# A change to a kernel

A Trainium2 kernel in raw Bass. Each change is traced through the code before it is run; then its result is given, and at the end why.

## The inputs

The reference program's inputs, by name, type and shape:

~~~text
x: float32 [4, 512, 512]
ctx_2048: float32 [4, 1024, 512]
g_xattn: float32 [1]
g_ffn: float32 [1]
L0_xattn_wq: float32 [512, 512]
L0_xattn_bq: float32 [512]
L0_xattn_wkv: float32 [1024, 512]
L0_xattn_bkv: float32 [1024]
L0_xattn_wp: float32 [512, 512]
L0_xattn_bp: float32 [512]
L0_ffn_gate_w: float32 [512, 1536]
L0_ffn_up_w: float32 [512, 1536]
L0_ffn_down_w: float32 [1536, 512]
L0_ffn_gate_scale: float32 [1536]
L0_ffn_up_scale: float32 [1536]
L0_ffn_down_scale: float32 [512]
~~~

## The kernel

This version passes the check below. Parts that the changes do not touch are left out, as marked.

~~~python
from contextlib import ExitStack
import numpy as np
import concourse.bass as bass
from concourse import mybir
ALU = mybir.AluOpType
ACT = mybir.ActivationFunctionType
AX = mybir.AxisListType
F32 = mybir.dt.float32
F16 = mybir.dt.float16
BF16 = mybir.dt.bfloat16
U16 = mybir.dt.uint16
P = 128
B, N, C = 4, 512, 512
M = 1024
H, DH = 16, 32
F = 1536
HG = P // DH
G = H // HG
CT, NT, MT, FT = C // P, N // P, M // P, F // P
# ... lines 20 to 28 left out
EARLY_V = ["V0", "V1", "V2"]
A_SEQ0 = (K_SEQ0 + TURNED + EARLY_V + [f"Q{c}" for c in range(CT)]
          + [f"V{m}" for m in range(len(EARLY_V), MT)])
A_BANK = {n: HEAD_RING[k % 6] for k, n in enumerate(A_SEQ0[:-MT + len(EARLY_V)])}
A_BANK.update({f"V{m}": FREE_RING[m % 4] for m in range(len(EARLY_V), MT)})
# ... lines 34 to 43 left out
D_BANK.update({n: FREE_RING[k % 4] for k, n in enumerate(WIDE)})
D_BANK_LAST = {n: k % 8 for k, n in enumerate(D_SEQ_LAST)}
def quads(g, a=0, b=2 * NT):
    return [("Q", g, i) for i in range(a, b)]
def pairs(g, a=0, b=4 * NT):
    return [("P", g, i) for i in range(a, b)]
PARTS = 2 * NT
DIFFS = [("D", g, i) for g in range(G) for i in range(PARTS)]
def rest(n):
    return [("R",) + DIFFS[n][1:]] + DIFFS[n + 1:n + 2]
STEPS0 = {"V3": [DIFFS[:1], rest(0)], "V4": [rest(1), rest(2)], "V5": [rest(3), rest(4)],
          "V6": [rest(5), rest(6), rest(7)], "V7": [[], [("S", 0, 0)], rest(8)]}
LEAD0 = rest(9)
# ... lines 57 to 63 stand in the diff
K_STEPS = {f"K{n}": [s] for n, s in zip(range(2, 8), quads(0, 0, 6))}
GU_LIST = quads(0, 6, 8) + quads(1, 0, 1) + [("S", 0, 0)] + quads(1, 1) + quads(2, 0, 1)
GU_STEPS = {f"GU{2 * i}": [s] for i, s in enumerate(GU_LIST)}
DOWN_BESIDE = (2, 8)
DOWN_LIST = [("S", 1, 0)] + quads(2, 1)
DOWN_STEPS = {f"DOWN{t}": DOWN_LIST[2 * t:2 * t + 2] for t in range(NT)}
UNIT_STEPS = {u: [s] for u, s in enumerate([("S", 2, 0)] + pairs(3), 1)}
UNIT_STEPS[4 * NT + 3] = [("S", 3, 0)]
UNIT_LISTS = [UNIT_LIST0] + [[s for u in sorted(UNIT_STEPS) for s in UNIT_STEPS[u]]] * (B - 1)
AHEAD_UNITS = ((3, 5, 7, 18, 20) + tuple(range(22, 30)), tuple(range(1, 6)) + tuple(range(8, 25)))
AHEAD = {**K_STEPS, **GU_STEPS, **DOWN_STEPS}
STREAM0 = [s for n in A_SEQ0 for part in STEPS0.get(n, []) for s in part] + LEAD0 + UNIT_LIST0
assert [s for s in STREAM0 if s[0] == "D"] == DIFFS
STREAM0 = [s for s in STREAM0 if s[0] in "RSW"]
STREAM = [s for n in WIDE for s in AHEAD.get(n, [])] + [s for u in range(G * MT) for s in UNIT_STEPS.get(u, [])]
FULLS, FULL_AT, FREE_BEFORE, FREE_AFTER, PREVIOUS = 0, {}, {}, {}, {}
_frees, _before = 0, None
for _b in range(B):
    for _s in (STREAM0 if _b == 0 else STREAM):
        FULLS += _s[0] != "W"
        FULL_AT[_b, _s], FREE_BEFORE[_b, _s], PREVIOUS[_b, _s] = FULLS, _frees, _before
        _frees += {"Q": 2, "P": 1, "R": 1, "S": 0, "W": 0}[_s[0]]
        FREE_AFTER[_b, _s] = _frees
        _before = (_b, _s)
REDUCES = 4 * NT
assert _frees == G * PARTS + (B - 1) * G * REDUCES
UNITS = G * MT
P_SLOTS = 8
ADDED, ADDED_LAST = (0, 2, 4, 6), (0, 1, 2, 3, 4, 5)
POOL_ADDS = (G - 1) * len(ADDED) * HG
# ... lines 94 to 107 stand in the diff
DVE_LOW = 2 * CT
DVE_WQ = DVE_LOW + 14
DVE_WP = DVE_WQ
DVE_SETUP = DVE_WP + 18
def a_count(name):
    return A_SEQ0.index(name) + 1
def a_free_count(name):
    return sum(n[0] not in "SX" for n in A_SEQ0[:A_SEQ0.index(name) + 1])
def hi_count(b, name):
    return b * len(HI_SEQ) + (HI_SEQ0 if b == 0 else HI_SEQ).index(name) + 1
def by_dve(name):
    return name[:2] not in ("OQ", "GU", "SX", "XT")
D_FREES = sum(map(by_dve, D_SEQ))
# ... lines 121 to 124 left out
def d_free_count(b, name):
    seq = d_seq(b)
    return b * D_FREES + sum(map(by_dve, seq[:seq.index(name) + 1]))
# ... lines 128 to 139 left out
def added(b, u):
    g, t = divmod(u, MT)
    return b > 0 and t in (ADDED if g < G - 1 else ADDED_LAST)
def pool_adds(b, u, j):
    g, t = divmod(u, MT)
    return (b - 1) * POOL_ADDS + (g * len(ADDED) + ADDED.index(t)) * HG + j + 1
def dve_adds(b, u, j):
    return (b - 1) * DVE_ADDS + ADDED_LAST.index(u % MT) * HG + j + 1
# ... lines 148 to 153 left out
def pair_count(b, u, j):
    return b * 2 * UNITS + 2 * u + j // 2 + 1
class Steps:
    def __init__(self, eng, sem):
        self.eng, self.sem, self.n = eng, sem, 0
    def mark(self, ins):
        ins.then_inc(self.sem, 1)
        self.n += 1
        return self.n
    def wait(self, n):
        self.eng.wait_ge(self.sem, n)
def build(nc, ctxT, x, wq, wkvT, wp, gate_w, up_w, down_w, bqT, bkT, bv, bp, gsT, usT, ds,
          g_x, g_f, out):
    with ExitStack() as ctx:
        def sb(name, shape, dt=F32):
            return ctx.enter_context(nc.sbuf_tensor(name, shape, dt))
        def sem(name):
            return ctx.enter_context(nc.semaphore(name))
# ... lines 172 to 189 left out
        bq_c = sb("bq_c", [P, CT])
        bk_c = sb("bk_c", [P, CT])
        gs_c = sb("gs_c", [P, FT])
        us_c = sb("us_c", [P, FT])
        g_c = sb("g_c", [P, 2])
        tg_c = sb("tg_c", [P, 2])
        sw_q = sb("sw_q", [P, CT])
        sw_p = sb("sw_p", [P, CT])
        small = sb("small", [P, 64])
        minus = sb("minus", [P, 64], F16)
        sx_in = sb("sx_in", [P, NT])
        table = sb("table", [P, 1])
        cf = sb("cf", [P, CT, CTX_CHUNK])
# ... lines 203 to 212 stand in the diff
        xs = sb("xs", [P, NT, C])
        xq = sb("xq", [P, NT, C], BF16)
        crow = sb("crow", [HG, 2, N], F16)
        mx = sb("mx", [P, 2, NT, 2, HG])
        cm = sb("cm", [P, NT, HG])
        st6 = sb("st6", [P, NT, 6])
        mv = sb("mv", [P, NT, 2])
        rstd = sb("rstd", [P, NT])
        am = sb("am", [P, NT])
        sx = sb("sx", [P, NT])
        rs = sb("rs", [P, NT])
        rden = sb("rden", [P, NT, H])
        diag = cf[:, :, :].rearrange("p c m -> p (c m)")
# ... lines 226 to 245 left out
        down = acc[:, 0:2, :]
        kept = (r1[:, 10:12, :], fus)
        f2 = r1[:, :, :].rearrange("p a n -> p (a n)").bitcast(F16).rearrange(
            "p (s t n) -> p s t n", s=2, t=FT)
        wst = w_up[:, :, :].rearrange("p c f -> p (c f)").bitcast(F32)[:, 0:CT * C].rearrange("p (t c) -> p t c", t=CT)
        wrows = w_down[:, 0:CT, :].bitcast(BF16)
        wdiag = w_down[:, CT:CT + 2, :].rearrange("p a n -> p (a n)").bitcast(F32)
        wkst = vv[:, :, :].rearrange("p (c a) n -> p c (a n)", c=CT)
        cst = r1[:, 0:8, :].rearrange("p (c a) n -> p c (a n)", c=CT)
        gates_in = sem("gates_in")
        biases_in, minus_in, wq_turned = sem("biases_in"), sem("minus_in"), sem("wq_turned")
        consts_in, wq_in, wp_in, wv_in = sem("consts_in"), sem("wq_in"), sem("wp_in"), sem("wv_in")
        wk_in = [sem(f"wk_in{c}") for c in range(CT)]
        c0_in, c0_in_last, ctx0_low = [sem(f"c0_in{c}") for c in range(CT)], sem("c0_in_last"), sem("ctx0_low")
        rows_ready, wv_low, xr_ready, x_copied = (
# ... lines 261 to 267 stand in the diff
        ctx_hi_done, ctx_ready = sem("ctx_hi_done"), sem("ctx_ready")
        xs_in, xn_ready, x_in, x_biased, stored, x_done = (
            sem("xs_in"), sem("xn_ready"), sem("x_in"), sem("x_biased"), sem("stored"), sem("x_done"))
        a_full, a_free, a_hi, qt_ready = sem("a_full"), sem("a_free"), sem("a_hi"), sem("qt_ready")
        dve_step, var_ready, rstd_ready = sem("dve_step"), sem("var_ready"), sem("rstd_ready")
        xq_ready, diag_ready, oy_ready, oq_ready, oqt_copied, x2_ready = (
            sem("xq_ready"), sem("diag_ready"), sem("oy_ready"), sem("oq_ready"), sem("oqt_copied"), sem("x2_ready"))
        stack_in = [sem("stack_in0"), sem("stack_in1")]
        m_full, m_free, cm_ready, crow_ready = sem("m_full"), sem("m_free"), sem("cm_ready"), sem("crow_ready")
        kdiff_ready, diff_full, diff_kept = sem("kdiff_ready"), sem("diff_full"), sem("diff_kept")
        s_full, exp_done, p_used = sem("s_full"), sem("exp_done"), sem("p_used")
        p_pool, p_dve, acc_read = sem("p_pool"), sem("p_dve"), sem("acc_read")
        o_full, o_out, den_out = sem("o_full"), sem("o_out"), sem("den_out")
        d_full, d_free, x2_hi, silu_done, fu_ready, f_hi, f_ready = (
            sem("d_full"), sem("d_free"), sem("x2_hi"), sem("silu_done"), sem("fu_ready"),
            sem("f_hi"), sem("f_ready"))
# ... lines 284 to 286 left out
        w_steps, w_at = [], {}
        def gate_steps(name, src, dst):
            rows = src.rearrange("(c p) f -> p c f", p=P)
            for c in range(CT):
                for k in range(F // WCH):
                    w_at[name, c, k] = len(w_steps)
                    w_steps.append((rows[:, c, k * WCH:(k + 1) * WCH], dst[:, c, k * WCH:(k + 1) * WCH]))
        def down_steps(tiles):
            rows = down_w.rearrange("(c p) f -> p c f", p=P)
            for c in tiles:
                w_at["down", c] = len(w_steps)
                w_steps.append((rows[:, c, :], w_down[:, c, :]))
# ... lines 299 to 302 left out
        assert len(w_steps) == W_STEPS
        block = ctx.enter_context(nc.Block())
        @block.sync
        def _(sp):
            wkv_rows = wkvT.rearrange("(c p) o -> p c o", p=P)
            for c in range(CT):
                sp.dma_start(wkst[:, c, 0:C], wkv_rows[:, c, 0:C]).then_inc(wk_in[c], 16)
            sp.dma_start(xs[:, :, :], x[0].rearrange("(t p) c -> p t c", p=P)).then_inc(xs_in, 16)
            sp.dma_start(cst[:, :, 512:M], ctxT[0].rearrange("(c p) m -> p c m", p=P)[:, :, 512:M]
                         ).then_inc(c0_in_last, 16)
            sp.dma_start(wst, wq.rearrange("(t p) c -> p t c", p=P)).then_inc(wq_in, 16)
            sp.dma_start(wkst[:, :, C:2 * C], wkv_rows[:, :, C:2 * C]).then_inc(wv_in, 16)
            for dst, src in ((gs_c[:, :], gsT), (us_c[:, :], usT),
# ... lines 316 to 321 stand in the diff
            sp.wait_ge(rows_ready, CT)
            sp.dma_start(wst, wp.rearrange("(t p) c -> p t c", p=P)).then_inc(wp_in, 16)
            def stack(dst_of, sources, g):
                for dst4, src in enumerate(sources):
                    for j in range(HG):
                        sp.dma_start(dst_of[dst4 * DH:(dst4 + 1) * DH, g % 2, j, :],
                                     src[j * DH:(j + 1) * DH, g, :]).then_inc(stack_in[g % 2], 16)
            def shift_row(b, g):
                sp.wait_ge(crow_ready, b * G + g + 1)
                sp.dma_start(qst[96:97, g % 2, :, :], crow[0:HG, g % 2, :]).then_inc(stack_in[g % 2], 16)
            def load_x(b):
                sp.dma_start(xs[:, :, :], x[b].rearrange("(t p) c -> p t c", p=P)).then_inc(xs_in, 16)
            def load_residual(b):
                sp.dma_start(xres[:, :, :], x[b].rearrange("(t p) c -> p t c", p=P)).then_inc(x_in, 16)
            for g in range(2):
                sp.wait_ge(a_free, a_free_count(f"K{2 * g + 1}"))
# ... lines 338 to 354 stand in the diff
                    sp.wait_ge(d_free, d_free_count(b, "K1"))
                    stack(kst, (khi, khi, klo), 0)
                    sp.wait_ge(d_free, d_free_count(b, "K3"))
                    stack(kst, (khi, khi, klo), 1)
                    shift_row(b + 1, 0)
                    sp.wait_ge(fu_ready, (b + 1) * FT)
                    stack(qst, (qhi, qlo, qhi), 1)
                    if b + 2 < B:
                        sp.wait_ge(d_full, d_full_count(b, f"GU{2 * FT - 1}"))
                        load_x(b + 2)
                    shift_row(b + 1, 1)
                rows = out[b].rearrange("(t p) c -> p t c", p=P)
                for t in range(NT):
                    sp.wait_ge(x_done, b * NT + t + 1)
                    sp.dma_start(rows[:, t, :], xres[:, t, :]).then_inc(stored, 16)
                if b < B - 1:
                    sp.wait_ge(stored, (b + 1) * NT * 16)
                    load_residual(b + 1)
            sp.wait_ge(stored, B * NT * 16)
        @block.gpsimd
        def _(pool):
# ... lines 376 to 389 left out
            def chunk_buffer(b, c):
                rows = acc[:, 2:4, :].rearrange("p a (c m) -> p a c m", c=CT)
                return (cf, rows[:, 1], rows[:, 0])[c % CHUNK_BUFFERS[b]]
            def load_ctx(b, c):
                pool.dma_start(chunk_buffer(b, c)[:, :, :], ctxT[b].rearrange("(c p) m -> p c m", p=P)[
                    :, :, c * CTX_CHUNK:(c + 1) * CTX_CHUNK]).then_inc(ctx_in[c % 3], 16)
            def split_ctx(b, c):
                n = (b - 1) * CHUNKS + c + 1
                pool.wait_ge(ctx_in[c % 3], ((b - 1) * len(range(c % 3, CHUNKS, 3)) + c // 3 + 1) * 16)
                cf = chunk_buffer(b, c)
                cols = slice(c * CTX_CHUNK, (c + 1) * CTX_CHUNK)
                nc.gpsimd.tensor_tensor(ctx_hi[:, :, cols], cf[:, :, :],
                                        zero[:, 0:1].unsqueeze(2).broadcast_to([P, CT, CTX_CHUNK]),
                                        ALU.add).then_inc(ctx_hi_done, 1)
                pool.wait_ge(ctx_hi_done, n)
                nc.gpsimd.tensor_tensor(ctx_lo[:, :, cols], cf[:, :, :], ctx_hi[:, :, cols],
                                        ALU.subtract).then_inc(ctx_ready, 1)
                pool.wait_ge(ctx_ready, n)
# ... lines 408 to 436 stand in the diff
                                        ALU.subtract).then_inc(wv_low, 1)
            def residual_bias(b):
                pool.wait_ge(x_in, (b + 1) * 16)
                for t in range(NT):
                    nc.gpsimd.tensor_tensor(xres[:, t, :], xres[:, t, :], bp_bc[:, :], ALU.add).then_inc(x_biased, 1)
            def chunk(b, c):
                split_ctx(b, c)
# ... lines 444 to 467 stand in the diff
                        continue
                    g, t = divmod(u, MT)
                    if u == 0:
                        pool.wait_ge(x_done, b * NT)
                    elif t == ADDED[0]:
                        pool.wait_ge(acc_read, (b - 1) * (G - 1) + g)
                    for j in range(HG):
                        i = u * HG + j
                        pool.wait_ge(exp_done, pair_count(b, u, j))
                        if t != ADDED[0]:
                            pool.wait_ge(p_pool, pool_adds(b, u, j) - HG)
                        other = zero[:, 0:1].broadcast_to([P, N]) if t == ADDED[0] else acc[:, j, :]
                        nc.gpsimd.tensor_tensor(acc[:, j, :], prob[:, i % P_SLOTS, :], other,
                                                ALU.add).then_inc(p_pool, 1)
                    if u == ADDED[2] and b < B - 1:
                        inverse_deviation(variance_of_x(b + 1))
                residual_bias(b)
            for b in range(B):
                if b == 0:
                    first_units()
                else:
                    add_units(b)
                inverse_deviation(variance_of_x2(b))
                ahead = b + 2 < B
                if ahead:
                    pool.wait_ge(d_full, d_full_count(b, "K7"))
# ... lines 494 to 501 stand in the diff
                    if ahead and i in CHUNKS_BY_GATES[b]:
                        chunk(b + 2, CHUNKS_BY_GATES[b].index(i))
                for c in range(len(CHUNKS_BY_GATES[b]) if ahead else CHUNKS, CHUNKS):
                    chunk(b + 2, c)
        @block.scalar
        def _(act):
            for c in range(CT):
                act.dma_start(cst[:, c, 0:512], ctxT[0][c * P:(c + 1) * P, 0:512]).then_inc(c0_in[c], 16)
            act.wait_ge(gates_in, 2 * 16)
            nc.scalar.activation(tg_c[:, :], g_c[:, :], ACT.Tanh).then_inc(act_setup, 1)
            for c in range(CT):
                act.wait_ge(wk_in[c], 16)
# ... lines 514 to 530 left out
            def k_half(full, count, bank_no, n):
                ct, half = divmod(n, 2)
                act.wait_ge(full, count)
                nc.scalar.activation(khi[:, ct, half * 512:(half + 1) * 512], bank(bank_no),
                                     ACT.Identity, bias=bk_c[:, ct:ct + 1]).then_inc(a_hi, 1)
            def first_k_halves(names):
                for name in names:
                    k_half(a_full, a_count(name), A_BANK[name], int(name[1:]))
# ... lines 539 to 552 left out
            x_turned(a_full, a_count, lambda name: A_BANK[name])
# ... lines 554 to 575 left out
            act.wait_ge(act_setup, 1)
            nc.scalar.activation(bp_bc[:, :], bp_bc[:, :], ACT.Copy, scale=tg_c[:, 0:1]).then_inc(act_setup, 1)
            nc.scalar.activation(ds_bc[:, :], ds_bc[:, :], ACT.Copy, scale=tg_c[:, 1:2]).then_inc(act_setup, 1)
            def projection_weights(u):
                if u in WP_ROWS:
                    half = WP_ROWS.index(u)
                    integer_rows(DVE_WP, range(2 * half, 2 * half + 2))
                if ("W", 0, 0) in UNIT_ENDS0.get(u, []):
                    act.wait_ge(pe_setup, 2)
                    for half in range(2):
                        nc.scalar.copy(wpT[:, 2 * half:2 * half + 2, :], bank(step_bank(0, ("W", 0, 0)) + half, dt=BF16).rearrange(
                            "p (c n) -> p c n", c=2)).then_inc(act_setup, 1)
                if ("W", 1, 0) in UNIT_ENDS0.get(u, []):
                    act.wait_ge(pe_setup, 3)
                    nc.scalar.activation(swp_bc[:, :], bank(step_bank(0, ("W", 1, 0))), ACT.Copy,
                                         scale=tg_c[:, 0:1]).then_inc(act_setup, 1)
            act.wait_ge(pool_setup, 3)
            for b in range(B):
                nc.scalar.activation(table[:, :], zero[:, :], ACT.Exp)
                for u in range(UNITS):
                    g, t = divmod(u, MT)
                    if u >= 2:
                        act.wait_ge(p_used, b * UNITS + u - 1)
                    for j in range(0, HG, 2):
                        if u >= 2 and added(b, u - 2):
                            if u - 2 < (G - 1) * MT:
# ... lines 602 to 617 left out
                act.wait_ge(p_used, (b + 1) * UNITS)
# ... lines 619 to 621 left out
                if b < B - 1:
# ... lines 623 to 625 left out
                    act.wait_ge(ctx_ready, (b + 1) * CHUNKS)
# ... lines 627 to 658 left out
                        f_split(i - 1)
                f_split(FT - 1)
        @block.vector
        def _(dve):
            step = Steps(dve, dve_step)
            setup = [0]
            def chain(ins, wait=True):
                ins.then_inc(dve_setup, 1)
                setup[0] += 1
                if wait:
                    dve.wait_ge(dve_setup, setup[0])
            def quantise_weight(dst_scale):
                tiles = range(CT)
# ... lines 672 to 686 stand in the diff
                        n = step.mark(nc.vector.tensor_reduce(am[:, t:t + 1], src[:, t, :], AX.X, ALU.max,
                                                              apply_absolute_value=True))
                    yield
                step.wait(n)
                n = step.mark(nc.vector.tensor_scalar(sx[:, :], am[:, :], 1.0 / 127.0, 1e-8, ALU.mult, ALU.max))
                step.wait(n)
                step.wait(step.mark(nc.vector.reciprocal(rs[:, :], sx[:, :])))
            def scaled(src, tiles):
                return [step.mark(nc.vector.tensor_scalar(src[:, t, :], src[:, t, :], rs[:, t:t + 1], 127.0,
                                                          ALU.mult, ALU.min)) for t in tiles]
            def raised(src, tiles, after):
                for t, n in zip(tiles, after):
                    step.wait(n)
                    yield nc.vector.tensor_scalar(src[:, t, :], src[:, t, :], -127.0, ROUND, ALU.max, ALU.add)
            def moments(src, halves=(range(NT),), after=None):
                for part in halves:
# ... lines 703 to 706 left out
                    yield
# ... lines 708 to 712 left out
                nc.vector.tensor_scalar(mv[:, :, 1], mv[:, :, 1], EPS, None, ALU.add).then_inc(var_ready, 1)
            def normalised(dst, src, tiles=range(NT)):
                return [nc.vector.tensor_scalar(dst[:, t, :], src[:, t, :], mv[:, t, 0:1], rstd[:, t:t + 1],
                                                ALU.subtract, ALU.mult) for t in tiles]
# ... lines 717 to 719 left out
            def scale_diagonals():
                for t in range(NT):
                    nc.vector.tensor_scalar(diag[:, t * P:(t + 1) * P], identf[:, :], sx_in[:, t:t + 1], None,
                                            ALU.mult).then_inc(diag_ready, 1)
            def x_ahead(n):
                halves = (range(0, 2), range(2, NT)) if n == 1 else [range(t, t + 1) for t in range(NT)]
                dve.wait_ge(xs_in, (n + 1) * 16)
                yield from moments(xs, halves)
                yield
                dve.wait_ge(rstd_ready, variance_of_x(n))
                for part in halves:
                    for ins in normalised(xs, xs, part):
                        ins.then_inc(xn_ready, 1)
                    yield
                dve.wait_ge(xn_ready, (n + 1) * NT)
                yield from scales(xs, sx_in, halves)
                ends = {}
                for part in halves:
                    ends.update(zip(part, scaled(xs, part)))
                    yield
                for part in (halves if n == 1 else (range(NT),)):
                    for ins in raised(xs, part, [ends[t] for t in part]):
                        ins.then_inc(xr_ready, 1)
                        if n > 1:
                            yield
                    if n == 1:
                        yield
            def k_low(b, n, bank_no, free):
                ct, half = divmod(n, 2)
                cols = slice(half * 512, (half + 1) * 512)
                dve.wait_ge(a_hi, hi_count(b, f"K{n}"))
                nc.vector.scalar_tensor_tensor(out=klo[:, ct, cols], in0=bank(bank_no),
                                               scalar=bk_c[:, ct:ct + 1], in1=khi[:, ct, cols],
                                               op0=ALU.add, op1=ALU.subtract).then_inc(free, 1)
            def q_scaled(n, src):
                nc.vector.scalar_tensor_tensor(
                    out=qt[:, n % 2, :], in0=src, scalar=sw_q[:, n:n + 1], in1=sx_bc,
                    op0=ALU.mult, op1=ALU.mult).then_inc(qt_ready, 1)
            def q_low(b, n, free):
                dve.wait_ge(a_hi, hi_count(b, f"Q{n}"))
                nc.vector.scalar_tensor_tensor(out=qlo[:, n, :], in0=qt[:, n % 2, :], scalar=bq_c[:, n:n + 1],
                                               in1=qhi[:, n, :], op0=ALU.add, op1=ALU.subtract).then_inc(free, 1)
            def key_difference(g):
                dve.wait_ge(a_hi, hi_count(0, f"K{2 * g + 1}"))
                nc.vector.tensor_tensor_reduce(kdiff[:, g % 2, :], khi[:, g, 0:512], khi[:, g, 512:1024], 0.5, -3.0e38,
                                               ALU.subtract, ALU.max, small[:, 9 + g:10 + g]).then_inc(kdiff_ready, 1)
            def maxima(b, steps):
                for s in steps:
# ... lines 768 to 780 left out
                    if kind == "Q":
                        t, half = divmod(i, 2)
# ... lines 783 to 786 left out
                    elif kind == "R":
                        n = g * PARTS + i
                        dve.wait_ge(diff_kept, n + 1)
                        for k in range(2):
                            j = 2 * (i % 2) + k
                            ins = nc.vector.tensor_tensor_reduce(
                                kept[n % 2][:, k, :], bank(PAIR + k), kept[n % 2][:, k, :], 1.0, -3.0e38, ALU.add,
# ... lines 794 to 800 left out
                    if i == {"Q": 2 * NT, "P": 4 * NT, "R": UNITS}[kind] - 1:
# ... lines 802 to 804 left out
            for c in range(CT):
                dve.wait_ge(split_hi, 2 * c + 1)
                chain(nc.vector.tensor_tensor(wkv_lo[:, c, 0:C], wkst[:, c, 0:C], wkv_hi[:, c, 0:C], ALU.subtract), False)
                dve.wait_ge(split_hi, 2 * c + 2)
                chain(nc.vector.tensor_tensor(ctx_lo[:, c, 0:512], cst[:, c, 0:512], ctx_hi[:, c, 0:512],
                                              ALU.subtract), False)
# ... lines 811 to 833 left out
            first_lows(K_SEQ0[7:])
            whole(wq_parts)
            assert setup[0] == DVE_WQ, setup[0]
            def projection_weights():
                dve.wait_ge(wp_in, 16)
                yield from quantise_weight(sw_p)
                for t in range(CT):
                    chain(nc.vector.tensor_scalar(wdiag[:, t * P:(t + 1) * P], identf[:, :], sw_p[:, t:t + 1], None,
                                                  ALU.mult), False)
                assert setup[0] == DVE_SETUP, setup[0]
            w_next = [0]
            def w_magnitudes():
                k = w_next[0]
# ... lines 847 to 861 stand in the diff
            wp_parts = projection_weights()
            dve.wait_ge(consts_in, 5 * 16)
            for n in range(len(EARLY_V)):
                v_tile(a_full, a_count(f"V{n}"), A_BANK[f"V{n}"], a_free, n)
            key_difference(0)
            dve.wait_ge(x_copied, 1)
            for n in range(CT):
                if n >= 2:
                    dve.wait_ge(a_free, a_free_count(f"Q{n - 2}"))
                dve.wait_ge(a_full, a_count(f"Q{n}"))
                q_scaled(n, bank(A_BANK[f"Q{n}"]))
                if n >= 1:
                    q_low(0, n - 1, a_free)
            q_low(0, CT - 1, a_free)
            key_difference(1)
            for n in range(len(EARLY_V), MT):
# ... lines 878 to 883 stand in the diff
                ahead = x_ahead(b + 1) if not last else None
                for u in range(UNITS):
                    g, t = divmod(u, MT)
                    maxima(b, (UNIT_STEPS if b else UNIT_STEPS0).get(u, []))
                    if b == 0 and u in WP_UNITS:
                        next(wp_parts, None)
                    if not last and u in AHEAD_UNITS[b > 0]:
                        next(ahead, None)
                    if b == 0:
                        maxima(0, UNIT_ENDS0.get(u, []))
                    if g == G - 1 and added(b, u):
                        if t == ADDED_LAST[0]:
                            dve.wait_ge(acc_read, b * (G - 1))
                        for j in range(HG):
                            i = u * HG + j
                            dve.wait_ge(exp_done, pair_count(b, u, j))
                            if t == ADDED_LAST[0]:
                                nc.vector.tensor_copy(acc[:, j, :], prob[:, i % P_SLOTS, :]).then_inc(p_dve, 1)
                            else:
                                dve.wait_ge(p_dve, dve_adds(b, u, j) - HG)
                                nc.vector.tensor_tensor(acc[:, j, :], acc[:, j, :], prob[:, i % P_SLOTS, :],
                                                        ALU.add).then_inc(p_dve, 1)
                    for _ in range(W_UNITS[u] if b == 0 else 0):
                        w_magnitudes()
                if not last:
                    assert next(ahead, "end") == "end"
                def next_v(*tiles):
                    for mt in tiles:
                        if not last:
                            v_tile(d_full, d_full_count(b, f"V{mt}"), d_bank(b, f"V{mt}"), d_free, mt)
# ... lines 914 to 921 left out
                for t in range(NT):
                    name = f"O{t}"
                    dve.wait_ge(d_full, d_full_count(b, name))
                    nc.vector.tensor_tensor(onrm[:, t, :].rearrange("p (h d) -> p h d", h=H),
                                            bank(d_bank(b, name)).rearrange("p (h d) -> p h d", h=H),
                                            rden[:, t, :].unsqueeze(2).broadcast_to([P, H, DH]),
                                            ALU.mult).then_inc(d_free, 1)
# ... lines 929 to 936 left out
                for t in range(NT):
# ... lines 938 to 941 left out
                    nc.vector.scalar_tensor_tensor(out=tmp[:, t % 2, :], in0=bank(d_bank(b, name)),
                                                   scalar=sx[:, t:t + 1], in1=swp_bc[:, :],
                                                   op0=ALU.mult, op1=ALU.mult).then_inc(d_free, 1)
                    dve.wait_ge(d_free, d_free_count(b, name))
                    x1_steps.append(step.mark(nc.vector.tensor_tensor(xres[:, t, :], xres[:, t, :], tmp[:, t % 2, :],
                                                                      ALU.add)))
                whole(moments(xres, after=x1_steps))
                next_v(5, 6)
                dve.wait_ge(rstd_ready, variance_of_x2(b))
                for ins in normalised(x2, xres):
                    ins.then_inc(x2_ready, 1)
                next_v(7)
                for c in range(CT):
                    dve.wait_ge(x2_hi, b * CT + c + 1)
                    nc.vector.tensor_tensor(x2T[:, 1, c, :], bank(d_bank(b, f"X2T{c}")), x2T[:, 0, c, :],
                                            ALU.subtract).then_inc(d_free, 1)
# ... lines 958 to 960 left out
                        name = f"Q{n}"
                        dve.wait_ge(d_full, d_full_count(b, name))
                        if n >= 2:
                            dve.wait_ge(d_free, d_free_count(b, f"Q{n - 2}"))
                        q_scaled(n, bank(d_bank(b, name)))
                        if n >= 1:
                            q_low(b + 1, n - 1, d_free)
                    q_low(b + 1, CT - 1, d_free)
                    for n in range(8):
                        maxima(b + 1, AHEAD.get(f"K{n}", []))
                        k_low(b + 1, n, d_bank(b, f"K{n}"), d_free)
                for i in range(FT):
# ... lines 973 to 980 stand in the diff
                        dve.wait_ge(f_ready, b * FT + i - 1)
                    nc.vector.scalar_tensor_tensor(out=fus[:, i % 2, :], in0=bank(d_bank(b, name)),
                                                   scalar=us_c[:, i:i + 1], in1=tmp[:, i % 2, :],
                                                   op0=ALU.mult, op1=ALU.mult).then_inc(fu_ready, 1)
                if b == 0:
                    dve.wait_ge(w_done, W_STEPS)
                for t in range(NT):
                    name = f"DOWN{t}"
                    if not last:
                        maxima(b + 1, AHEAD.get(name, []))
                    dve.wait_ge(d_full, d_full_count(b, name))
                    if t >= 2:
                        dve.wait_ge(x_done, b * NT + t - 1)
                    nc.vector.tensor_tensor(down[:, t % 2, :], bank(d_bank(b, name)), ds_bc[:, :],
                                            ALU.mult).then_inc(d_free, 1)
                    dve.wait_ge(d_free, d_free_count(b, name))
                    nc.vector.tensor_tensor(xres[:, t, :], xres[:, t, :], down[:, t % 2, :], ALU.add).then_inc(x_done, 1)
        @block.tensor
        def _(pe):
            def turn(out, blocks, last=None):
# ... lines 1001 to 1003 left out
                if last is not None:
# ... lines 1005 to 1011 left out
            def pair(out, terms, last, between=()):
# ... lines 1013 to 1020 left out
                assert not between
# ... lines 1022 to 1026 left out
            def k_product(out, n, full, between=()):
                ct, half = divmod(n, 2)
# ... lines 1029 to 1041 left out
            def difference(s):
# ... lines 1043 to 1052 left out
                else:
                    pe.wait_ge(a_free, a_free_count(f"V{MT - 1}"))
# ... lines 1055 to 1060 left out
            def maxima(b, s):
# ... lines 1062 to 1068 left out
                if before is None:
# ... lines 1070 to 1072 left out
                elif before[1][0] == "W":
                    pe.wait_ge(act_setup, 5 + before[1][1])
# ... lines 1075 to 1079 left out
                if kind == "W" and g == 0:
# ... lines 1081 to 1083 left out
                if kind == "W":
# ... lines 1085 to 1104 left out
                elif kind == "Q":
                    t, half = divmod(i, 2)
# ... lines 1107 to 1115 left out
            def scores(b, u, j):
                g, t = divmod(u, MT)
# ... lines 1118 to 1125 left out
                else:
                    pe.wait_ge(a_free, a_free_count(f"V{MT - 1}"))
# ... lines 1128 to 1131 left out
            def values(b, u):
                g, t = divmod(u, MT)
                if u == 0:
                    pe.wait_ge(m_free, FREE_BEFORE[b, next(s for s in UNIT_LISTS[b] if s[0] in "PRS")])
                    if b == 0:
                        pe.wait_ge(diff_kept, sum(step_bank(0, s) == DIFF for s in DIFFS))
# ... lines 1138 to 1140 left out
                for j in range(HG):
                    h = g * HG + j
                    mm = nc.tensor.matmul(ps[j * DH:(j + 1) * DH, O_BANK, :],
                                          vv[:, t, h * DH:(h + 1) * DH], prob[:, (u * HG + j) % P_SLOTS, :],
                                          start=(t == 0), stop=(t == MT - 1))
                if t == MT - 1:
# ... lines 1147 to 1149 left out
            def sums(b, u):
                if added(b, u):
                    return
                g = u // MT
                for j in range(HG):
                    mm = nc.tensor.matmul(ps[j * DH:(j + 1) * DH, DEN_BANK, :], esel[:, g, :],
                                          prob[:, (u * HG + j) % P_SLOTS, :],
                                          start=(u == (0 if b == 0 else 1)), stop=(u == UNITS - 1))
                mm.then_inc(p_used, 1)
            def totals(b, g):
# ... lines 1160 to 1163 left out
                for j in range(HG):
                    mm = nc.tensor.matmul(ps[j * DH:(j + 1) * DH, DEN_BANK, :], esel[:, g, :], acc[:, j, :],
# ... lines 1166 to 1174 left out
            def k_paced(name, high, low):
                ct, half = divmod(int(name[1:]), 2)
# ... lines 1177 to 1186 left out
                mm.then_inc(a_full, 1)
# ... lines 1188 to 1190 left out
            for k, name in enumerate(K_SEQ0):
# ... lines 1192 to 1196 left out
                else:
                    k_product(bank(A_BANK[name]), int(name[1:]), a_full)
            def first_v(n):
                name = f"V{n}"
                a_wait(name)
                v_product(bank(A_BANK[name]), n, a_full, [lambda part=part: [maxima(0, s) for s in part]
# ... lines 1203 to 1205 left out
            scales_product(bank(A_BANK["SX"]), a_full)
            pe.wait_ge(xq_ready, NT)
            for n in range(CT):
                a_wait(f"XT{n}")
                turn_x(A_BANK[f"XT{n}"], n, a_full)
            pe.wait_ge(wv_low, CT)
            for n in range(len(EARLY_V)):
                if n == len(EARLY_V) - 1:
# ... lines 1214 to 1218 left out
            for n in range(CT):
                a_wait(f"Q{n}")
                q_product(bank(A_BANK[f"Q{n}"]), n, a_full)
            for n in range(len(EARLY_V), MT):
# ... lines 1223 to 1227 left out
            for b in range(B):
                last = b == B - 1
                for u in range(UNITS):
                    g, t = divmod(u, MT)
                    beside = list(UNIT_STEPS.get(u, []) if b else UNIT_ENDS0.get(u, []))
# ... lines 1233 to 1249 left out
                values(b, UNITS - 1)
                if b > 0:
                    totals(b, G - 1)
                sums(b, UNITS - 1)
                for name in d_seq(b):
# ... lines 1255 to 1260 left out
                    if before is None:
# ... lines 1262 to 1270 left out
                    if kind == "V":
                        if n == 0:
                            pe.wait_ge(ctx_ready, (b + 1) * CHUNKS)
# ... lines 1274 to 1306 left out
                    elif kind == "GU":
                        i, k = divmod(n, 2)
                        if n == 0:
                            pe.wait_ge(d_free, d_free_count(b, f"X2T{CT - 1}"))
                        if b == 0 and i % (WCH // P) == 0:
                            pe.wait_ge(w_done, w_at[("gate", "up")[k], CT - 1, i // (WCH // P)] + 1)
# ... lines 1313 to 1316 left out
                    else:
                        for i in range(FT):
                            if ahead and i in DOWN_BESIDE:
                                ahead.pop(0)()
                            if n == 0:
                                if b == 0:
                                    pe.wait_ge(w_done, w_at["down", i] + 1)
# ... lines 1324 to 1362 left out
~~~

## The check

Each version is built for the chip and then run in the instruction-level simulator with its race detector on. The run must end, and the outputs must be finite and agree with the reference within bounds. A version can fail by a data race, a semaphore race, a deadlock, NaN or inf, wrong values, a read of memory that it has not written, or a refusal by the build. The simulator fills memory that was never written with NaN and refuses most reads of bytes that still belong to an earlier tile. The race detector takes semaphore waits and drains, with what follows from them, as order. Queue order serves between TensorE's matmuls and transposes, except in the row-tile case below; on another engine it does not order a compute instruction's write after an earlier compute instruction's read, whatever the distance. It also counts as data races, when nothing orders them, two engines on one PSUM bank and 32-partition quadrant, reads included; two matmuls from different row tiles of one tiling mode into one bank and quadrant; and two Pool instructions in which different Q7 cores both read or both write the same 16 partitions, the cores being counted from each operand's start partition. A wait on an engine's compute instruction covers its earlier compute instructions. Most reads of SBUF or PSUM bytes last written under another tensor's name are refused, padding included.

## Change 1, to the kernel above

~~~diff
--- before.py
+++ after.py
@@ -57,7 +57,7 @@
 _first = 10
 UNIT_STEPS0 = {u: rest(_first + u) if _first + u < len(DIFFS) else [] for u in range(G * MT)}
 UNIT_ENDS0 = {PARTS * g - 1 - _first: [("S", g - 1, 0)] for g in range(2, G + 1)}
-UNIT_ENDS0.update({16: [("W", 0, 0)], 18: [("W", 1, 0)]})
+UNIT_ENDS0.update({8: [("W", 0, 0)], 10: [("W", 1, 0)]})
 UNIT_STEPS0[1] = UNIT_STEPS0[1] + [("K", 2, 0)]
 UNIT_STEPS0[7] = UNIT_STEPS0[7] + [("K", 3, 0)]
 UNIT_LIST0 = [s for u in range(G * MT) for s in UNIT_STEPS0[u] + UNIT_ENDS0.get(u, [])]
@@ -94,14 +94,22 @@
 DVE_ADDS = len(ADDED_LAST) * HG
 CTX_CHUNK = 128
 CHUNKS = M // CTX_CHUNK
-CHUNKS_BY_GATES = ((3, 6, 9), (1, 2, 4, 5, 7, 8, 10, 11))
-CHUNK_BUFFERS = (None, 1, 2, 3)
+CHUNKS_BY_GATES = ((1, 2, 4, 5, 7, 8, 10, 11),) * 2
+CHUNK_BUFFERS = (None, 1, 3, 3)
 WCH = 512
 WARM = 40
 W_STEPS = 3 * (C * F // P // WCH)
-W_UNITS = (1,) * 18 + (1, 0, 1, 1, 1) + (1, 1, 1, 1, 1, 1, 1, 1, 0)
-WP_UNITS, WP_ROWS = (9, 10, 11, 13), (12, 14)
-W_VARIANCE, W_GATES = 10, sum(W_UNITS)
+W_EARLY = 6
+W_UNITS = tuple(int(u not in (2, 11)) for u in range(UNITS))
+WP_UNITS, WP_ROWS = (0, 1, 2, 3, 4, 5, 6), (4, 6)
+W_VARIANCE = 16
+W_ALL = 28
+W_BUFFER = [k % (4 if k < W_ALL else 2) for k in range(W_STEPS)]
+W_BEFORE = [max((i for i in range(k) if W_BUFFER[i] == W_BUFFER[k]), default=None) for k in range(W_STEPS)]
+W_COUNT = [W_BUFFER[:k + 1].count(W_BUFFER[k]) for k in range(W_STEPS)]
+assert W_EARLY + sum(W_UNITS) == W_STEPS
+W_AHEAD = {"shift0": 7, "shift1": 14, "stack2": 16, "keys2": 18, "shift2": 21, "stack3": 23, "keys3": 25, "shift3": 28,
+           "residual": 30}
 DOWN_FREE = 6
 STACK_DMAS = 6 * HG + 1
 X_COPIES = 1 + CT
@@ -203,10 +211,11 @@
         acc = sb("acc", [P, HG, N])
         ctx_hi = sb("ctx_hi", [P, CT, M], F16)
         ctx_lo = sb("ctx_lo", [P, CT, M], F16)
-        w_in = acc[:, 0:2, :]
         kdiff = acc[:, 3, :].bitcast(F16).rearrange("p (s n) -> p s n", s=2)
-        w_mag = acc[:, 2, :].bitcast(BF16).rearrange("p (s n) -> p s n", s=2)
         xres = sb("xres", [P, NT, C])
+        w_in = (acc[:, 0, :], acc[:, 1, :], xres[:, 0, :], xres[:, 1, :])
+        mags = (acc[:, 2, :].bitcast(BF16), xres[:, 2, :].bitcast(BF16))
+        w_mag = [mags[n // 2][:, n % 2 * WCH:(n % 2 + 1) * WCH] for n in range(4)]
         vv = sb("vv", [P, MT, C])
         kst = sb("kst", [P, 2, HG, M], F16)
         qst = sb("qst", [P, 2, HG, N], F16)
@@ -261,7 +270,7 @@
             sem("rows_ready"), sem("wv_low"), sem("xr_ready"), sem("x_copied"))
         pool_setup, dve_setup, act_setup, pe_setup, split_hi, pre_step = (
             sem("pool_setup"), sem("dve_setup"), sem("act_setup"), sem("pe_setup"), sem("split_hi"), sem("pre_step"))
-        w_loaded = [sem("w_loaded0"), sem("w_loaded1")]
+        w_loaded = [sem("w_loaded0"), sem("w_loaded1"), sem("w_loaded2"), sem("w_loaded3")]
         rows_set = sem("rows_set")
         w_mask, w_magnitude, w_done, w_step = sem("w_mask"), sem("w_magnitude"), sem("w_done"), sem("w_step")
         ctx_in = [sem("ctx_in0"), sem("ctx_in1"), sem("ctx_in2")]
@@ -316,6 +325,14 @@
                              (bv_bc[:, :], bv.partition_broadcast(P)), (bp_bc[:, :], bp.partition_broadcast(P)),
                              (ds_bc[:, :], ds.partition_broadcast(P))):
                 sp.dma_start(dst, src).then_inc(consts_in, 16)
+            loads = [0]
+            def load_weights(upto):
+                for k in range(loads[0], upto):
+                    if W_BEFORE[k] is not None:
+                        sp.wait_ge(w_done, W_BEFORE[k] + 1)
+                    sp.dma_start(w_in[W_BUFFER[k]], w_steps[k][0]).then_inc(w_loaded[W_BUFFER[k]], 16)
+                loads[0] = max(loads[0], upto)
+            load_weights(4)
             sp.wait_ge(rows_set, 1)
             sp.dma_start(kst[96:97, :, :, :].rearrange("p s j (a n) -> p (s j a) n", n=64), minus[:, :]
                          ).then_inc(minus_in, 16)
@@ -338,17 +355,29 @@
                 stack(kst, (khi, khi, klo), g)
                 sp.wait_ge(a_free, a_free_count(f"Q{g}"))
                 stack(qst, (qhi, qlo, qhi), g)
-            load_residual(0)
             sp.wait_ge(xq_ready, NT)
             load_x(1)
+            load_weights(W_AHEAD["shift0"])
             shift_row(0, 0)
+            load_weights(W_AHEAD["shift1"])
             shift_row(0, 1)
             for b in range(B):
                 for g in range(2, G):
+                    if b == 0:
+                        load_weights(W_AHEAD[f"stack{g}"])
                     sp.wait_ge(s_full, pair_count(b, (g - 1) * MT - 1, HG - 1))
                     stack(qst, (qhi, qlo, qhi), g)
+                    if b == 0:
+                        load_weights(W_AHEAD[f"keys{g}"])
                     stack(kst, (khi, khi, klo), g)
+                    if b == 0:
+                        load_weights(W_AHEAD[f"shift{g}"])
                     shift_row(b, g)
+                if b == 0:
+                    load_weights(W_AHEAD["residual"])
+                    sp.wait_ge(w_done, W_ALL)
+                    load_residual(0)
+                    load_weights(W_STEPS)
                 if b < B - 1:
                     sp.wait_ge(d_free, d_free_count(b, "Q0"))
                     stack(qst, (qhi, qlo, qhi), 0)
@@ -408,29 +437,21 @@
             def inverse_deviation(n):
                 pool.wait_ge(var_ready, n)
                 nc.gpsimd.tensor_tensor(rstd[:, :], mv[:, :, 1], mhalf[:, :], ALU.pow).then_inc(rstd_ready, 1)
-            def w_load(k):
-                pool.dma_start(w_in[:, k % 2, :], w_steps[k][0]).then_inc(w_loaded[k % 2], 16)
             nc.gpsimd.memset(minus[:, :], -1.0).then_inc(rows_set, 1)
             pool.wait_ge(pool_setup, 7)
             for g in range(G):
                 nc.gpsimd.memset(esel[:, g, g:g + 1], 1.0).then_inc(rows_set, 1)
             def round_weights(k):
+                w, mag = w_in[W_BUFFER[k]], w_mag[W_BUFFER[k]]
                 pool.wait_ge(w_magnitude, k + 1)
-                nc.gpsimd.tensor_tensor(w_in[:, k % 2, :], w_in[:, k % 2, :], w_mag[:, k % 2, :],
-                                        ALU.add).then_inc(w_step, 1)
+                nc.gpsimd.tensor_tensor(w, w, mag, ALU.add).then_inc(w_step, 1)
                 pool.wait_ge(w_step, k + 1)
-                nc.gpsimd.tensor_tensor(w_steps[k][1], w_in[:, k % 2, :], w_mag[:, k % 2, :],
-                                        ALU.subtract).then_inc(w_done, 1)
-                if k + 2 < W_STEPS:
-                    pool.wait_ge(w_done, k + 1)
-                    w_load(k + 2)
+                nc.gpsimd.tensor_tensor(w_steps[k][1], w, mag, ALU.subtract).then_inc(w_done, 1)
             inverse_deviation(1)
             for c in range(CT):
                 pool.wait_ge(split_hi, 2 * CT + c + 1)
                 nc.gpsimd.tensor_tensor(ctx_lo[:, c, 512:M], cst[:, c, 512:M], ctx_hi[:, c, 512:M],
                                         ALU.subtract).then_inc(ctx0_low, 1)
-            w_load(0)
-            w_load(1)
             for c in range(CT):
                 pool.wait_ge(split_hi, 3 * CT + c + 1)
                 nc.gpsimd.tensor_tensor(wkv_lo[:, c, C:2 * C], wkst[:, c, C:2 * C], wkv_hi[:, c, C:2 * C],
@@ -444,24 +465,20 @@
                 if c + CHUNK_BUFFERS[b] < CHUNKS:
                     load_ctx(b, c + CHUNK_BUFFERS[b])
             def first_units():
-                pool.wait_ge(act_setup, 2)
-                pool.wait_ge(a_full, a_count(f"V{MT - 1}"))
-                load_ctx(1, 0)
-                done = 0
                 for k in range(W_STEPS):
+                    if k == W_EARLY:
+                        pool.wait_ge(a_full, a_count(f"V{MT - 1}"))
+                        load_ctx(1, 0)
                     if k == w_at["up", 0, 0]:
                         pool.wait_ge(pe_setup, 3)
-                        residual_bias(0)
-                    if k == W_GATES:
-                        for c in range(done, CHUNKS):
-                            chunk(1, c)
-                        return
                     round_weights(k)
                     if k == W_VARIANCE:
                         inverse_deviation(variance_of_x(1))
-                    if k % 2 and done < CHUNKS:
-                        chunk(1, done)
-                        done += 1
+                    c, odd = divmod(k - W_EARLY, 2)
+                    if odd and 0 <= c < CHUNKS:
+                        chunk(1, c)
+                pool.wait_ge(act_setup, 2)
+                residual_bias(0)
             def add_units(b):
                 for u in range((G - 1) * MT):
                     if not added(b, u):
@@ -494,8 +511,6 @@
                     for c in range(CHUNK_BUFFERS[b + 2]):
                         load_ctx(b + 2, c)
                 for i in range(FT):
-                    if b == 0 and W_GATES + i < W_STEPS:
-                        round_weights(W_GATES + i)
                     pool.wait_ge(f_hi, b * FT + i + 1)
                     nc.gpsimd.tensor_tensor(f2[:, 1, i, :], fus[:, i % 2, :], f2[:, 0, i, :],
                                             ALU.subtract).then_inc(f_ready, 1)
@@ -672,15 +687,15 @@
                 for t in tiles:
                     chain(nc.vector.tensor_reduce(small[:, t:t + 1], wst[:, t, :], AX.X, ALU.max,
                                                   apply_absolute_value=True), t == CT - 1)
-                yield
+                    if t % 2:
+                        yield
                 chain(nc.vector.tensor_scalar(dst_scale[:, :], small[:, 0:CT], 1.0 / 127.0, 1e-8, ALU.mult, ALU.max))
                 chain(nc.vector.reciprocal(small[:, CT:2 * CT], dst_scale[:, :]))
                 for t in tiles:
                     w = wst[:, t, :]
                     chain(nc.vector.tensor_scalar(w, w, small[:, CT + t:CT + t + 1], 127.0, ALU.mult, ALU.min))
                     chain(nc.vector.tensor_scalar(w, w, -127.0, ROUND, ALU.max, ALU.add), False)
-                    if t % 2:
-                        yield
+                    yield
             def scales(src, sx, halves=(range(NT),)):
                 for part in halves:
                     for t in part:
@@ -847,15 +862,14 @@
                 if k == W_STEPS:
                     return
                 w_next[0] += 1
-                dve.wait_ge(w_loaded[k % 2], 16 * (k // 2 + 1))
-                if k >= 2:
-                    dve.wait_ge(w_done, k - 1)
-                nc.vector.tensor_scalar(w_mag[:, k % 2, :].bitcast(U16),
-                                        w_in[:, k % 2, :].bitcast(U16).rearrange("p (n h) -> p n h", h=2)[:, :, 1],
+                w, mag = w_in[W_BUFFER[k]], w_mag[W_BUFFER[k]]
+                dve.wait_ge(w_loaded[W_BUFFER[k]], 16 * W_COUNT[k])
+                if W_BEFORE[k] is not None:
+                    dve.wait_ge(w_done, W_BEFORE[k] + 1)
+                nc.vector.tensor_scalar(mag.bitcast(U16), w.bitcast(U16).rearrange("p (n h) -> p n h", h=2)[:, :, 1],
                                         0x7F80, None, ALU.bitwise_and).then_inc(w_mask, 1)
                 dve.wait_ge(w_mask, k + 1)
-                nc.vector.tensor_scalar(w_mag[:, k % 2, :], w_mag[:, k % 2, :], 2.0 ** -6, 1.5 * 2.0 ** 20,
-                                        ALU.max, ALU.mult).then_inc(w_magnitude, 1)
+                nc.vector.tensor_scalar(mag, mag, 2.0 ** -6, 1.5 * 2.0 ** 20, ALU.max, ALU.mult).then_inc(w_magnitude, 1)
             def v_tile(full, count, bank_no, free, mt):
                 dve.wait_ge(full, count)
                 nc.vector.tensor_tensor(vv[:, mt, :], bank(bank_no), bv_bc[:, :], ALU.add).then_inc(free, 1)
@@ -878,6 +892,7 @@
                 for part in STEPS0.get(f"V{n}", []):
                     maxima(0, part)
                 v_tile(a_full, a_count(f"V{n}"), A_BANK[f"V{n}"], a_free, n)
+                w_magnitudes()
             maxima(0, LEAD0)
             for b in range(B):
                 last = b == B - 1
@@ -973,8 +988,6 @@
                     name = f"GU{2 * i + 1}"
                     if not last:
                         maxima(b + 1, AHEAD.get(f"GU{2 * i}", []))
-                    if b == 0:
-                        w_magnitudes()
                     dve.wait_ge(d_full, d_full_count(b, name))
                     dve.wait_ge(silu_done, b * FT + i + 1)
                     if i >= 2:
~~~

### Trace

1. The hunks, in order.
- UNIT_ENDS0: the two W steps move from units 16/18 to 8/10.
- Constants: chunk schedule and CHUNK_BUFFERS, W_EARLY, W_UNITS, WP_UNITS/WP_ROWS, W_ALL, W_BUFFER/W_BEFORE/W_COUNT, W_AHEAD.
- Buffers: `w_in` becomes four rows (acc 0, acc 1, xres 0, xres 1); magnitudes lie in acc 2 and xres 2.
- Semaphores: `w_loaded` grows from 2 to 4.
- SP: weight loads move there as `load_weights`; `load_residual(0)` moves behind `w_done >= W_ALL`.
- Pool: `w_load` is removed, `round_weights` takes new slots, `first_units` runs all W_STEPS and adds the residual bias last, and rounding leaves the gate loop.
- DVE: `quantise_weight` yields change, `w_magnitudes` takes new slots, a call is added in the late V loop, and the call in the GU loop is removed.

2. Sizes. `W_STEPS = 3 * (512 * 1536 // 128 // 512)` = 36: gate 0..11, down tiles 6..11 at 12..17, up 18..29, down tiles 0..5 at 30..35. G = 4, MT = 8, UNITS = 32. `W_UNITS` is 1 except at units 2 and 11, so its sum is 30. The assert gives 6 + 30 = 36, and the build goes on.

3. W step placement. Do the projection weights exist by unit 8? `quantise_weight` yields after t = 1 and t = 3, then after each of four tiles: six yields. The `next` calls at units 0..6 are seven; the seventh issues the diagonals and ends with the count assert. Act's rows at unit 4 need tiles 0 and 1, done by unit 3; the rows at unit 6 need tiles 2 and 3, done by unit 5. The W steps at 8 and 10 follow. This closes.

4. Weight slots. For k < 28 the slot is k % 4, afterwards k % 2. k = 4 has W_BEFORE 0 and waits `w_done >= 1`. k = 28 has slot 0, W_BEFORE 24, waits 25. k = 35 has slot 1, W_BEFORE 33, waits 34. W_COUNT for slot 0 at k = 28 is 8 (0, 4, ..., 24, 28), so the DVE waits 128, which is the eighth load on `w_loaded0`. Slots 2 and 3 stop at k = 27. Each load semaphore has at most one load in flight, since the next waits for the previous user's `w_done`. A two-DMA mix on one semaphore is therefore excluded.

5. xres rows. Can the residual load overwrite staging? `sp.wait_ge(w_done, W_ALL)` needs steps 0..27 done, and later steps use only acc 0, 1 and the mags in acc 2. Pool's `w_done` increment sits on the subtract that reads both w and mag. The residual write is ordered.

6. Can the SP queue block on its own loads? Up to 7: k = 6 waits `w_done >= 3`, and magnitudes 0, 1, 2 come at V3, V4, V5, before any group-0 shift row is needed. Up to 14: k = 13 waits 10; magnitude 9 comes at unit 5, ahead of group 1 at unit 8. Up to 21: k = 20 waits 17; magnitude 16 comes at unit 13, ahead of unit 16. Up to 28: k = 27 waits 24; magnitude 23 comes at unit 20, ahead of unit 24. Pool's `pe_setup >= 3` before k = 18 opens at unit 10, while the DVE's magnitude 15 at unit 12 needs only `w_done >= 12`. No cycle shows here.

7. Destinations. `wst` lies in w_up and the projection rows in w_down; Pool writes w_up first at k = 18, behind `pe_setup >= 3`. The down steps for tiles 0..5, where the projection rows lie, come later. The buffers are free by then. The ctx chunk for b = 1 uses one buffer, cf; its load waits for V7's product, and `diag` is consumed earlier on the same TensorE queue. The left-out lines hold the other acc aliases, if any; nothing is concluded on them.

8. How many magnitudes does the DVE make? The added call stands in `for n in range(len(EARLY_V), MT)`, that is n = 3, 4, 5, 6, 7: five calls, k = 0..4. The unit loop has `for _ in range(W_UNITS[u] if b == 0 else 0)`: thirty calls. Unit 0 takes k = 5, unit 1 k = 6, unit 3 k = 7, unit 10 k = 14, unit 12 k = 15, unit 31 k = 34. The total is 35, and `w_next[0]` ends at 35. W_EARLY is 6, but it only places Pool's wait for V7 and its context loads and chunks, and feeds the assert; it adds no DVE call.

9. Does another call make up the missing one? The old version made 30 calls in units and up to 12 more through the removed block `if b == 0: w_magnitudes()` in the GU loop, six of them effective. That block is gone. The printed DVE lines from the definition to the end of the unit loop contain no other call. Left-out stretches after the units cannot be read, but the old constant `W_GATES = sum(W_UNITS)` accounts for exactly the 30 steps before the gates without a hidden call.

10. Consequence. Pool in `first_units` reaches k = 35 and executes `pool.wait_ge(w_magnitude, k + 1)`, needing 36. The semaphore stops at 35, so `w_done` stops at 35. Pool never reaches `residual_bias(0)`, `inverse_deviation(variance_of_x2(0))` or the f2 loop. The DVE's second-norm part waits `rstd_ready >= variance_of_x2(b)`, which Pool must raise, and later `dve.wait_ge(w_done, W_STEPS)` needs 36. PE's wait for down tile 5 also needs 36. The SP load of k = 35 needs only 34 and completes, so the data is there and nobody takes it up. Every engine ends up waiting.

11. Weighing. Slots, residual order, SP waits and W placement all close on printed lines. The count of 35 magnitudes against 36 roundings is met on every schedule. The expected failure is a hang in batch 0, after the units, with Pool at `w_magnitude >= 36`. The remaining doubt is a `w_magnitudes` call in left-out DVE lines, or an unseen alias that would race earlier.

Verdict before the run: it deadlocks (chance of passing: 10 in 100).

### Result

The version deadlocked.

~~~text
DeadlockException: Deadlock detected!
simulate(): machine quiescent with 19 timeline(s) still parked — deadlock:
  core 0 I-1893: parked on SemWait { wait: SyncWait { sync_type: semaphore, id: 179, ant_name: Some("d_full"), wait_mode: sem_ge_imm, wait_value: Some(22), wait_reg: None }, receive_overhead_ns: 8 }
  core 0 I-252: parked on SemWait { wait: SyncWait { sync_type: semaphore, id: 180, ant_name: Some("d_free"), wait_mode: sem_ge_imm, wait_value: Some(22), wait_reg: None }, receive_overhead_ns: 0 }
  core 0 I-3514: parked on SemWait { wait: SyncWait { sync_type: semaphore, id: 145, ant_name: Some("x_biased"), wait_mode: sem_ge_imm, wait_value: Some(4), wait_reg: None }, receive_overhead_ns: 11 }
[cut]
~~~

## Trying a fix

Steps 8 to 10 found it. The parked `x_biased` wait for 4 fits them: all four increments come from `residual_bias(0)`, behind Pool's unmet `w_magnitude >= 36`. One DVE call is missing; after V7 it makes six early magnitudes, as `W_EARLY` counts, and keeps the first five in place.

~~~diff
--- before.py
+++ after.py
@@ -894,4 +894,5 @@
                 v_tile(a_full, a_count(f"V{n}"), A_BANK[f"V{n}"], a_free, n)
                 w_magnitudes()
+            w_magnitudes()
             maxima(0, LEAD0)
             for b in range(B):
~~~

The calls become 5 + 1 + 30 = 36, so Pool reaches the residual bias. Magnitudes from k = 5 on move up one place: k = 15 at unit 10 needs 12 roundings, k = 16 at unit 12 follows the W step at unit 10, and SP's loads precede each use. The main risk is a later fault that the hang hid, such as an alias of `acc` or `xres` in left-out lines. Chance of passing: 82 in 100.

The patched version passed the check.

The run confirms that one more magnitude call lets the kernel end with right values; it was not run on a chip. The patch cures the fault: 5 + 1 + 30 calls meet 36 roundings. No part of the change is given up; the magnitudes from k = 5 on only stand one place earlier in the Vector queue. The assert `W_EARLY + sum(W_UNITS) == W_STEPS` still counts constants and not calls, so a check that `w_next[0]` equals `W_STEPS` would fit after the unit loop of batch 0.

## Why change 1 failed

The deciding rule is in the code: a `wait_ge` above the total that the increments issued add to its semaphore never passes. Before the change, the GU loop's twelve calls covered the six steps left after the units, and `if k == W_STEPS: return` made the surplus calls harmless; the new placement issues 35 calls for 36 steps. The Trainium skill's page "Debugging Trainium Hangs" lists unsatisfiable semaphore waits as a cause of hangs, so a chip would hang too (not run).

The trace in hindsight. The forecast was right, and by the real cause. Steps 8 and 10 decided it, and both hold. Step 10 names `rstd_ready` and `w_done` as Vector waits; the message adds a dependence on `x_biased`, which fits its remark that Pool never reaches `residual_bias(0)`. Step 9 leaned in part on left-out lines; the deadlock and the one-call repair settle the doubt about a hidden call. Step 7 left possible aliases of `acc` open; the patched version keeps those buffers and passes, which settles them for the simulator only.

To carry over. When a change moves producer calls into other loops and gives the consumer the full count, count the calls the loops really issue, and check that any assert on the total uses the same loop bounds.
